# A change to a kernel

A Trainium2 kernel in raw Bass. Each change is traced through the code before it is run; then its result is given, and at the end why.

## The inputs

From the reference program:

~~~python
kernel_name = 'mk_seq_postln_d2_jaxref_r8_4cc7a8'
~~~

The reference program's inputs, by name, type and shape:

~~~text
L0_attn_hidden_states: float32 [1, 2048, 128]
L0_attn_qkv_w: float32 [384, 128]
L0_attn_q_norm_w: float32 [128]
L0_attn_k_norm_w: float32 [128]
L0_attn_lr_proj_w: float32 [12, 128]
L0_attn_lr_proj_b: float32 [12]
L0_attn_w0: float32 [4, 64, 32]
L0_attn_w1: float32 [4, 32, 64]
L0_attn_w2: float32 [4, 64, 32]
L0_ffn_router_w: float32 [8, 128]
L0_ffn_W1: float32 [8, 128, 512]
L0_ffn_b1: float32 [8, 512]
L0_ffn_W2: float32 [8, 512, 128]
L0_ffn_b2: float32 [8, 128]
L1_attn_Wq: float32 [128, 1024]
L1_attn_Wk: float32 [128, 1024]
L1_attn_Wv: float32 [128, 1024]
L1_attn_Wo: float32 [1024, 128]
L1_attn_bo: float32 [128]
L1_ffn_router_DE: float32 [128, 8]
L1_ffn_w1_eDF: float32 [8, 128, 352]
L1_ffn_w3_eDF: float32 [8, 128, 352]
L1_ffn_w2_eFD: float32 [8, 352, 128]
L1_ffn_ws1_DF: float32 [128, 352]
L1_ffn_ws3_DF: float32 [128, 352]
L1_ffn_ws2_FD: float32 [352, 128]
~~~

## The kernel

This version passes the check below. Parts that the changes do not touch are left out, as marked.

~~~python
from contextlib import ExitStack
import numpy as np
import concourse.bass as bass
import concourse.mybir as mybir
F32 = mybir.dt.float32
F32R = mybir.dt.float32r
BF16 = mybir.dt.bfloat16
I32 = mybir.dt.int32
U32 = mybir.dt.uint32
ALU = mybir.AluOpType
ACT = mybir.ActivationFunctionType
AX = mybir.AxisListType
P = 128
LN_EPS = 1e-5
TILE = 256
TP = TILE // P
CREDIT = 1000
class Tick:
    def __init__(self, counter, value, loop=None):
        self.counter, self.value, self.loop = counter, value, loop
# ... lines 21 to 26 left out
        self.book, self.name, self.n = book, name, n
# ... lines 28 to 38 left out
class Counter:
    def __init__(self, book, name, step, credit=CREDIT):
        self.book, self.name, self.step = book, name, step
# ... lines 42 to 46 left out
    def mark(self, instruction):
        instruction.then_inc(self.sem, self.step)
        self.count += self.step
        return Tick(self, self.count, self.book.loop)
class Queue:
    def __init__(self, book, name, engine):
        self.book, self.name, self.engine = book, name, engine
        self.counter = Counter(book, f"done_{name}", 1)
        self.seen = {}
    def wait(self, *ticks):
        for t in ticks:
            if t is None:
                continue
            loop, value = t.loop, t.value
            if loop is not None and not loop.open:
                value += (loop.n - 1) * loop.per(t.counter)
                loop = None
            key = (t.counter, loop)
            if self.seen.get(key, -1) >= value:
                continue
            self.seen[key] = value
            if loop is None:
                self.engine.wait_ge(t.counter.sem, value)
            else:
                self.engine.wait_ge(t.counter.sem, loop.index * loop.per(t.counter) + value)
    def done(self, instruction):
        return self.counter.mark(instruction)
class Book:
    def __init__(self, nc, ctx, known):
        self.nc, self.ctx, self.known, self.found = nc, ctx, known, {}
        self.counters, self.loop, self.events = [], None, {}
# ... lines 78 to 80 left out
    def dma(self, name, credit=CREDIT):
        return Counter(self, name, 16, credit)
    def run(self, name, n, body):
        loop = Loop(self, name, n)
        for q in self.queues:
            q.seen = {k: v for k, v in q.seen.items() if k[1] is None}
        with self.nc.Fori(0, n, 1) as i:
            loop.index, self.loop = i, loop
            self.events[name] = {}
            body(i)
        self.loop = None
        loop.close()
        for q in self.queues:
            q.seen = {k: v for k, v in q.seen.items() if k[1] is None}
def bcast(ap, shape):
    return ap.to_broadcast(list(shape))
class Net:
    def __init__(self, nc, ctx, known, io):
        self.nc, self.ctx, self.io = nc, ctx, io
        self.book = Book(nc, ctx, known)
        self.PE, self.A, self.V, self.G, self.S = self.book.queues
        self.psum = ctx.enter_context(nc.psum_tensor("psum", [P, 8, 512], F32))
        self.scratch = None
    def note(self, key, tick):
        book = self.book
        book.events[book.loop.name][key] = tick
        book.found[("event", book.loop.name, key)] = (tick.counter.name, tick.value - tick.loop.start[tick.counter])
    def prev(self, key):
        book, loop = self.book, self.book.loop
        if ("event", loop.name, key) not in book.known:
            return None
        name, offset = book.known[("event", loop.name, key)]
        counter = next(c for c in book.counters if c.name == name)
        return Tick(counter, loop.start[counter] + offset - loop.per(counter), loop)
# ... lines 115 to 118 left out
    def sb(self, name, shape, dt=F32, ctx=None):
        return (ctx or self.ctx).enter_context(self.nc.sbuf_tensor(name, shape, dt))
class Carry:
    def __init__(self, n, name):
        self.n, self.name, self.now = n, name, {}
    def get(self, key):
        if key in self.now:
            return self.now[key]
        if self.n.book.loop is not None:
            return self.n.prev(key)
        return self.n.book.events.get(self.name, {}).get(key)
# ... lines 130 to 134 left out
    def loop(self, count, body):
# ... lines 136 to 142 left out
def constants(n):
    nc, G = n.nc, n.G
    n.ident = n.sb("ident", [P, P])
# ... lines 146 to 148 left out
    n.before = n.sb("before", [P, P])
    n.eps = n.sb("eps", [P, 4])
# ... lines 151 to 154 left out
    G.wait(ts[-1])
    def keep(t, pattern, base, mult, op=ALU.is_ge, fill=0.0):
        k = G.done(nc.gpsimd.affine_select(out=t, in_=t, pattern=pattern, compare_op=op, fill=fill, base=base,
                                           channel_multiplier=mult))
        G.wait(k)
# ... lines 160 to 167 left out
    n.e_less = n.sb("e_less", [P, 8])
    n.steps = n.sb("steps", [P, 16])
    n.count = n.sb("count", [P, 24])
    for t, step, base in ((n.e_less, 1, -8), (n.steps, TILE, 0), (n.count, 1, 0)):
        i32 = n.sb(f"i32_{base}_{step}", [P, t.shape[1]], I32)
        k = G.done(nc.gpsimd.iota(i32[:, :], pattern=[[step, t.shape[1]]], base=base, channel_multiplier=0))
        G.wait(k)
        n.t_const = G.done(nc.gpsimd.tensor_copy(t[:, :], i32[:, :]))
HEADS, DH, HID, CHUNK = 4, 32, 64, 256
TPC = CHUNK // P
# ... lines 178 to 198 stand in the diff
        N0 = sb("N0", [P, 129])
        aI = sb("aI", [P, len(NS), P])
        wraw = sb("wraw", [P, 3, P])
        lraw = sb("lraw", [12, P])
        w02 = sb("w02", [HID, 2, HEADS, DH])
        nw = sb("nw", [P, 2, P])
        lb = sb("lb", [P, 12])
        d_w = n.book.dma("ttt_weights")
        for dst, src in (
            (wraw[:, :, :], io["L0_attn_qkv_w"].rearrange("(a p) d -> p a d", p=P)),
# ... lines 209 to 212 left out
            (nw[:, 0, :], io["L0_attn_q_norm_w"].rearrange("(a d) -> a d", a=1).to_broadcast([P, P])),
            (nw[:, 1, :], io["L0_attn_k_norm_w"].rearrange("(a d) -> a d", a=1).to_broadcast([P, P])),
# ... lines 215 to 226 left out
        t_wT = A.done(nc.scalar.activation(lwT[:, :], ps[:, 0, 384:396], ACT.Copy))
# ... lines 228 to 232 left out
        t_lb = V.done(nc.vector.tensor_scalar(lb[:, :], lb[:, :], BASE_LR_INV, None, ALU.add))
# ... lines 234 to 237 left out
        def row_norms(w, t_in, out, t_free):
            A.wait(t_in, t_free)
            t_sq = A.done(nc.scalar.activation(sqw[:, :, :], w[:, :, :], ACT.Square))
            PE.wait(t_sq, n.t_b3)
            t_s = PE.done(nc.tensor.matmul(ps[:, 3, 0:2 * HID], n.blocks[:, :], sqw[:, 0:2, :], start=True, stop=True))
            V.wait(t_sq)
            t_r = V.done(nc.vector.tensor_reduce(rs[:, 0:1], sqw[:, 2, :], AX.X, ALU.add))
            A.wait(t_s, t_r)
            t1 = A.done(nc.scalar.activation(out[:, 0:2 * HID], ps[:, 3, 0:2 * HID], ACT.Sqrt))
            return A.done(nc.scalar.activation(out[:, 128:129], rs[:, 0:1], ACT.Sqrt)), t1
        def blocks_of(t_w, t_free):
            V.wait(t_w, t_free)
            t_wb = V.done(nc.vector.tensor_tensor(
                WB[:, :, :, :], bcast(Wc[:, :, :].unsqueeze(2), [P, 3, HEADS, HID]),
                bcast(n.mask4[:, :, :].unsqueeze(1), [P, 3, HEADS, HID]), ALU.mult))
            PE.wait(t_wb)
            for g in range(2):
                t = PE.done(nc.tensor.transpose(ps[:, 7, g * P:(g + 1) * P],
                                                WB[:, 2, 2 * g:2 * g + 2, :].rearrange("p a b -> p (a b)"), n.ident[:, :]))
            A.wait(t, t_free)
            return t_wb, A.done(nc.scalar.activation(W1T[:, :, :].rearrange("p a b -> p (a b)"), ps[:, 7, 0:256], ACT.Copy))
        n.t_b3 = None
        V.wait(t_Wc)
# ... lines 261 to 413 stand in the diff
                                                 W1T[:, g, :], start=(g == 0), stop=(g == 1)))
            V.wait(k)
            yc = y_all[:, bass.ds(c * TPC, TPC), :]
            t_y = V.done(nc.vector.tensor_tensor(yc, ps[:, 2, 0:256].rearrange("p (a b) -> p a b", a=TPC),
                                                 x_all[:, bass.ds(c * TPC, TPC), :], ALU.add))
            V.wait(t_y)
# ... lines 420 to 455 stand in the diff
                    for t in range(TPC):
                        k = nc.tensor.matmul(ps[h * DH:(h + 1) * DH, 3, m * HID:(m + 1) * HID],
                                             lhs[:, t, h * DH:(h + 1) * DH], rhs[:, t * 256 + h * HID:t * 256 + (h + 1) * HID],
# ... lines 459 to 466 stand in the diff
            t = V.done(nc.vector.tensor_reduce(fn[:, :], sqw[:, :, :], AX.X, ALU.add))
            PE.wait(t)
            t = PE.done(nc.tensor.matmul(ps[:, 3, 256:259], n.blocks[:, :], fn[:, :], start=True, stop=True))
            A.wait(t)
            t = A.done(nc.scalar.activation(fn[:, :], ps[:, 3, 256:259], ACT.Sqrt))
            V.wait(t)
            t = V.done(nc.vector.tensor_scalar(fn[:, :], fn[:, :], 1e-7, None, ALU.add))
            V.wait(t)
            t = V.done(nc.vector.reciprocal(fn[:, :], fn[:, :]))
# ... lines 476 to 482 stand in the diff
            A.wait(k01)
            for m, rows in ((0, ps[0:HID, 4, 0:P]), (1, ps[HID:P, 4, 0:P]), (2, ps[0:HID, 6, 0:P])):
                if m == 2:
# ... lines 486 to 491 stand in the diff
                for m in range(3):
                    PE.wait(tXT[m])
                    tA[m] = PE.done(nc.tensor.matmul(ps[:, 4 + m, 0:P], XT[:, m, :], XT[:, m, :], start=True, stop=True))
                for m in range(3):
                    V.wait(tA[m])
                    tAb[m] = V.done(nc.vector.tensor_tensor(Ab[:, m, :], ps[:, 4 + m, 0:P], n.blocks[:, :], ALU.mult))
                for m in range(3):
                    PE.wait(tAb[m])
# ... lines 500 to 505 stand in the diff
                for m in range(3):
                    PE.wait(tG[m], tX[m])
                    k = nc.tensor.matmul(ps[:, 4 + m, 256:256 + HID], Gm[:, m, :], X[:, m, :], start=True, stop=True)
                    if not last:
                        k = nc.tensor.matmul(ps[0:HID, 4 + m, 384:512], X[:, m, :], Gm[:, m, :], start=True, stop=True)
                    k = PE.done(k)
                    if not last:
# ... lines 513 to 518 stand in the diff
            t_r, _ = row_norms(Wn, t_Wn, NR, None)
            V.wait(t_r, t_N0)
            t = V.done(nc.vector.tensor_scalar(NR[:, :], NR[:, :], 1e-5, None, ALU.add))
            V.wait(t)
            t = V.done(nc.vector.reciprocal(NR[:, :], NR[:, :]))
            V.wait(t)
            t = V.done(nc.vector.tensor_tensor(NR[:, :], NR[:, :], N0[:, :], ALU.mult))
# ... lines 526 to 541 stand in the diff
        t = n.V.done(n.nc.vector.bn_stats(stats[:, i, :], y_all[:, i, :]))
    return t
def layer_norm(n, y_all, stats, t_stats, out):
    nc, V, A = n.nc, n.V, n.A
    NT = y_all.shape[1]
    mv, sd = n.mv, n.sd
    V.wait(t_stats)
    for i in range(NT):
        t = V.done(nc.vector.bn_aggr(mv[:, i, :], stats[:, i, :]))
    A.wait(t)
    t = A.done(nc.scalar.activation(sd[:, :], mv[:, :, 1:2].rearrange("p a b -> p (a b)"), ACT.Sqrt, bias=n.eps[:, 1:2]))
    V.wait(t)
    t = V.done(nc.vector.reciprocal(sd[:, :], sd[:, :]))
# ... lines 555 to 559 left out
def transpose_all(n, x_all, xT, t_x, banks=(0, 1)):
    nc, PE, A = n.nc, n.PE, n.A
    PE.wait(t_x)
    free = [None] * len(banks)
    for g in range(x_all.shape[1] // 4):
        k = g % len(banks)
        PE.wait(free[k])
        for i in range(4):
            t = PE.done(nc.tensor.transpose(n.psum[:, banks[k], i * P:(i + 1) * P], x_all[:, 4 * g + i, :], n.ident[:, :]))
        A.wait(t)
        free[k] = A.done(nc.scalar.activation(xT[:, g * 512:(g + 1) * 512], n.psum[:, banks[k], :], ACT.Copy))
    return free[k]
def router(n, xT, rT, t_in, bank):
    nc, PE = n.nc, n.PE
    E = rT.shape[1]
    PE.wait(t_in)
    NT = xT.shape[1] // P
# ... lines 577 to 579 left out
def top_one(n, sb, logits, t_logits):
    nc, V, G = n.nc, n.V, n.G
    NT, E = logits.shape[1:]
# ... lines 583 to 598 left out
def capacity(n, sb, logits, mx, hot, t_mx, t_hot, cap):
    nc, V, A, PE = n.nc, n.V, n.A, n.PE
    NT, E = hot.shape[1:]
    ps = n.psum
# ... lines 603 to 620 left out
    t_hb = V.done(nc.vector.tensor_copy(hotb[:, :, :], hot[:, :, :]))
# ... lines 622 to 631 left out
    for i in range(NT):
# ... lines 633 to 643 left out
        PE.wait(t, t_hb)
# ... lines 645 to 661 left out
def dispatch(n, sb, hot, t_hot, tiles, bank, slots, experts):
    nc, V, PE = n.nc, n.V, n.PE
    NT, E = hot.shape[1:]
    ps = n.psum
# ... lines 666 to 681 left out
    src, d = 0, 1
    while d < NT:
# ... lines 684 to 687 left out
        src, d = 1 - src, 2 * d
# ... lines 689 to 717 left out
def scatter(n, rows, x_all, slots, t_in, name):
    n.G.wait(*t_in)
# ... lines 720 to 723 left out
def gather_add(n, rows, got, slots, t_in, name, base, y_all, stats):
    n.G.wait(*t_in)
    NT = got.shape[1]
# ... lines 727 to 736 left out
class Tiles:
    def __init__(self, n, sb, name, x_rows, y_rows, bank_in, bank_out):
        self.n, self.c = n, Carry(n, name)
        self.x_rows, self.y_rows = (r.rearrange("(t p) d -> p t d", p=P) for r in (x_rows, y_rows))
        self.xt, self.xT, self.yT, self.yt = (sb("tile_" + a, [P, 2, TILE]) for a in ("x", "xT", "yT", "y"))
        self.bank_in, self.bank_out = bank_in, bank_out
        self.d_x = [n.book.dma(f"{name}_x{u}") for u in range(2)]
        self.d_y = [n.book.dma(f"{name}_y{u}") for u in range(2)]
    def load(self, t, u):
        n, c = self.n, self.c
        n.S.wait(c.get(f"in{u}"))
# ... lines 748 to 757 left out
    def turn_out(self, t, u):
# ... lines 759 to 764 left out
        n.A.wait(k, c.get(f"st{u}"))
        k = n.A.done(n.nc.scalar.activation(self.yt[:, u, :], n.psum[:, self.bank_out, TILE:2 * TILE], ACT.Copy))
        c.put("out_free", k)
        n.S.wait(k)
        c.put(f"st{u}", self.d_y[u].mark(n.nc.sync.dma_start(
            self.y_rows[:, bass.ds(t * TP, TP), :], self.yt[:, u, :].rearrange("p (a d) -> p a d", a=TP))))
    def run(self, tiles, experts, prepare_up, prepare_down, up, down):
        def step(t, s, load=True, prep=True, out=True, dn=True):
            if prep:
                e = expert(t + 1)
                self.turn_in(1 - s)
                prepare_up(e, 1 - s)
            if load:
                self.load(t + 3, 1 - s)
            up(s)
            if out:
                self.turn_out(t - 2, s)
            if dn:
                down(1 - s)
            if prep:
                prepare_down(e, 1 - s)
        def expert(t):
            return self.n.nc.vector.value_load(experts[0:1, bass.ds(t, 1)], min_val=0, max_val=self.n.experts - 1)
        for u in range(2):
            self.load(u, u)
        self.turn_in(0)
        e = expert(0)
        prepare_up(e, 0)
        prepare_down(e, 0)
        self.load(2, 0)
        step(0, 0, out=False, dn=False)
        step(1, 1, out=False)
        pairs = (tiles - 6) // 2
        self.c.loop(pairs, lambda i: [step(2 * i + 2 + u, u) for u in range(2)])
        for t in range(2 * pairs + 2, tiles + 2):
            if t < tiles:
                step(t, t % 2, t + 3 < tiles, t + 1 < tiles)
            else:
                self.turn_out(t - 2, t % 2)
                if t == tiles:
                    down(1 - t % 2)
        return [self.c.get(f"st{u}") for u in range(2)]
def relu_experts(n, x_all, y_all, stats, t_x):
    nc, io, PE, A, V, G, S, ps = n.nc, n.io, n.PE, n.A, n.V, n.G, n.S, n.psum
    E, _, F = io["L0_ffn_W1"].shape
    FC = F // P
    NT = x_all.shape[1]
    cap = -(-NT * P * 5 // (4 * E))
    tiles = n.tiles
    with ExitStack() as mem:
        sb = lambda name, shape, dt=F32: n.sb("r_" + name, shape, dt, mem)
# ... lines 816 to 823 left out
        d_s, d_w = n.book.dma("relu_small"), n.book.dma("relu_weights")
        for dst, src in ((rraw[:, :], io["L0_ffn_router_w"]), (b1raw[:, :], io["L0_ffn_b1"]), (b2raw[:, :], io["L0_ffn_b2"])):
            t_s = d_s.mark(nc.sync.dma_start(dst, src))
        for dst, src in ((W1[:, :].rearrange("p (e f) -> p e f", e=E), io["L0_ffn_W1"].rearrange("e p f -> p e f")),
                         (W2[:, :].rearrange("p (g d) -> p g d", d=P), io["L0_ffn_W2"].rearrange("e (c p) d -> p (e c) d", p=P))):
# ... lines 829 to 854 left out
        get, put = tl.c.get, tl.c.put
        S.wait(t_sc)
# ... lines 857 to 866 left out
        def up(u):
            PE.wait(get(f"xT{u}"), get(f"W1{u}"), get(f"h{u}"))
# ... lines 869 to 886 left out
        t_st = tl.run(tiles, experts, prepare_up, prepare_down, up, down)
# ... lines 888 to 891 left out
def softmax_attention(n, x_all, y_all, stats, t_x):
    nc, io, PE, A, V, G, S, ps = n.nc, n.io, n.PE, n.A, n.V, n.G, n.S, n.psum
    NT = x_all.shape[1]
    T = NT * P
    D = 64
    QT = 512
    NU = T // QT
    pairs = io["L1_attn_Wq"].shape[1] // (2 * D)
    scale = 1.0 / float(np.sqrt(D))
# ... lines 901 to 903 left out
    with ExitStack() as mem:
        sb = lambda name, shape, dt=F32: n.sb("a_" + name, shape, dt, mem)
        xT = sb("xT", [P, T])
# ... lines 907 to 924 left out
        def get(key):
            if key in state:
                return state[key]
            if n.book.loop is not None:
                return n.prev(key)
            return n.book.events.get("heads", {}).get(key)
# ... lines 931 to 935 left out
        def load_qkv(pair, par):
            cols = slice(pair * P, (pair + 1) * P) if isinstance(pair, int) else bass.ds(pair * P, P)
            S.wait(get(f"Wq{par}"), get(f"Wk{par}"), get(f"Wv{par}"))
# ... lines 939 to 943 left out
        def load_o(pair, par):
            rows = slice(pair * P, (pair + 1) * P) if isinstance(pair, int) else bass.ds(pair * P, P)
            S.wait(get(f"Wo{par}"))
            put(f"do{par}", d_o[par].mark(nc.sync.dma_start(Wo[:, par, :], io["L1_attn_Wo"][rows, :])))
        def keys_job(par, qt, h, bank):
# ... lines 949 to 957 left out
            G.wait(k, get(f"K{par}"), get("pool_last"))
# ... lines 959 to 971 left out
        def queries_job(par, u, qt, h, bank):
# ... lines 973 to 981 left out
            G.wait(k, get("pool_last"))
# ... lines 983 to 1025 left out
        def weigh(step, par, u, kc):
# ... lines 1027 to 1042 left out
            for q, at, key, op in ((V, slice(POOL, 2 * QT), "addv", nc.vector.tensor_tensor),
                                   (G, slice(0, POOL), "addg", nc.gpsimd.tensor_tensor)):
                q.wait(get(f"exp{buf}"), get(f"{key}"), get(f"sums{u}") if kc == 1 else None)
# ... lines 1046 to 1060 left out
        def reciprocal_job(u, part, bank):
            at = slice(part * P, (part + 1) * P)
# ... lines 1063 to 1085 left out
        A.wait(t_b, t_x)
        t_y = A.done(nc.scalar.activation(y_all[:, :, :], bcast(bo[:, :].unsqueeze(2), [P, NT, P]), ACT.Copy))
        t_xT = transpose_all(n, x_all, xT, t_x, (0, 1, 2, 3))
        PE.wait(t_xT)
# ... lines 1090 to 1102 left out
        ready = dict(state)
# ... lines 1104 to 1106 left out
        def body(i, last):
            units = 2 * NU
            for g in range(units):
# ... lines 1110 to 1112 left out
                ga, gq = ((g + 1) // NU) % 2, (g + 1) % NU
# ... lines 1114 to 1160 left out
        S.wait(ready["dq0"])
# ... lines 1162 to 1171 left out
        for part in range(4):
# ... lines 1173 to 1175 left out
        for qt in range(NU):
# ... lines 1177 to 1179 left out
            at = slice(4 * qt, 4 * qt + 4)
# ... lines 1181 to 1187 left out
def gated_experts(n, x_all, y_all, stats, t_x):
    nc, io, PE, A, V, G, S, ps = n.nc, n.io, n.PE, n.A, n.V, n.G, n.S, n.psum
    E, _, F = io["L1_ffn_w1_eDF"].shape
    FC = -(-F // P)
    FP, FL = FC * P, F - (FC - 1) * P
    NT = x_all.shape[1]
    tiles = n.tiles
    QT = 512
    with ExitStack() as mem:
        sb = lambda name, shape, dt=F32: n.sb("g_" + name, shape, dt, mem)
# ... lines 1198 to 1206 left out
        for part in (w2v[lo:P, :, FC - 1, :], ws2[lo:P, FC - 1, :], ws13[:, :, F:FP], w13s[:, :, :, F:FP]):
            t_pad = V.done(nc.vector.memset(part, 0.0))
        d_w = [n.book.dma(f"gated_weights{i}") for i in range(3)]
        S.wait(t_pad)
        full = (FC - 1) * P
        t_w = [None] * 3
        for part, dst, src in (
            (0, rT[:, :], io["L1_ffn_router_DE"]),
            (1, ws13[:, 0, 0:F], io["L1_ffn_ws1_DF"]), (1, ws13[:, 1, 0:F], io["L1_ffn_ws3_DF"]),
            (1, ws2[:, 0:FC - 1, :], io["L1_ffn_ws2_FD"][0:full, :].rearrange("(c p) d -> p c d", p=P)),
            (1, ws2[0:FL, FC - 1, :], io["L1_ffn_ws2_FD"][full:F, :]),
            (2, w13[:, :, 0, :], io["L1_ffn_w1_eDF"].rearrange("e p f -> p e f")),
# ... lines 1219 to 1224 left out
        xT = sb("xT", [P, NT * P])
        xg = sb("xg", [P, NT, P])
        with ExitStack() as tmp:
            tb = lambda name, shape, dt=F32: n.sb("gr_" + name, shape, dt, tmp)
            gate = tb("gate", [P, NT])
            t_xT = transpose_all(n, x_all, xT, t_x)
# ... lines 1231 to 1235 left out
            G.wait(t)
# ... lines 1237 to 1240 left out
        sg = sb("sg", [P, FC, QT])
        hh = sb("hh", [P, FC, QT])
        def shared(i):
            PE.wait(n.prev("t"), n.prev("h"))
# ... lines 1245 to 1249 left out
            for c in range(FC):
                A.wait(ks[c], n.prev("h"))
# ... lines 1252 to 1255 left out
                V.wait(k, ks[FC + c], n.prev("down"))
                k = V.done(nc.vector.tensor_tensor(hh[:, c, :], ps[:, 3 + c, :], sg[:, c, :], ALU.mult))
            n.note("h", k)
            PE.wait(k, n.prev("y"))
# ... lines 1260 to 1265 left out
            at = bass.ds(i * 4, 4)
# ... lines 1267 to 1270 left out
        sig = sb("sig", [P, FC * TILE])
# ... lines 1272 to 1274 left out
        get, put = tl.c.get, tl.c.put
        S.wait(t_sc)
# ... lines 1277 to 1283 left out
        def up(u):
            PE.wait(get(f"xT{u}"), get(f"w13{u}"), get("gated"))
            hp = ps[:, 0:6, :].rearrange("p b t -> p (b t)")
            at = [3 * u * 512 + b * TILE for b in range(6)]
# ... lines 1288 to 1305 left out
        t_st = tl.run(tiles, experts, prepare_up, prepare_down, up, down)
# ... lines 1307 to 1309 left out
def program(nc, known, io, out, debug=None, start=0):
    with ExitStack() as ctx:
        n = Net(nc, ctx, known, io)
        NT = io["L0_attn_hidden_states"].shape[1] // P
# ... lines 1314 to 1317 left out
        x_all = n.sb("x_all", [P, NT, P])
        y_all = n.sb("y_all", [P, NT, P])
        stats = n.sb("stats", [P, NT, 6])
        n.mv = n.sb("mv", [P, NT, 2])
        n.sd = n.sb("sd", [P, NT])
        n.x_rows = [nc.dram_tensor(f"x_rows{i}", (n.tiles * TILE, P), F32, kind="Internal").ap() for i in range(2)]
        n.y_rows = [nc.dram_tensor(f"y_rows{i}", (n.tiles * TILE, P), F32, kind="Internal").ap() for i in range(2)]
        n.G.wait(n.t_const)
        zero = n.sb("zero", [P, P])
        t = n.G.done(nc.gpsimd.memset(zero[:, :], 0.0))
        d_z = n.book.dma("zero_rows")
        n.A.wait(t)
        for i in range(2):
            n.t_zero = d_z.mark(nc.scalar.dma_start(n.x_rows[i].rearrange("(t p) d -> p t d", p=P),
                                                    bcast(zero[:, :].unsqueeze(1), [P, n.tiles * TP, P])))
        d_in = n.book.dma("x_in")
        src = io["L0_attn_hidden_states"] if not start else debug["x"]
        t_in = d_in.mark(nc.sync.dma_start(x_all[:, :, :], src.rearrange("b (t p) d -> p (b t) d", p=P)))
        n.V.wait(t_in)
        d = n.book.dma("dbg")
        def dump(name, src, t):
            if debug and name in debug:
# ... lines 1340 to 1346 stand in the diff
        n.settle()
        if start < 2:
            t = relu_experts(n, x_all, y_all, stats, t_in)
            t_in = layer_norm(n, y_all, stats, t, x_all)
            dump("x2", x_all, t_in)
        if start < 3:
            t = softmax_attention(n, x_all, y_all, stats, t_in)
            t_in = layer_norm(n, y_all, stats, t, x_all)
            dump("x3", x_all, t_in)
        t = gated_experts(n, x_all, y_all, stats, t_in)
        t_in = layer_norm(n, y_all, stats, t, x_all)
        n.S.wait(t_in, n.t_zero)
        n.S.wait(d.mark(nc.sync.dma_start(out.rearrange("b (t p) d -> p (b t) d", p=P), x_all[:, :, :])))
        return n.book.found
_INS = ['L0_attn_hidden_states', 'L0_attn_qkv_w', 'L0_attn_q_norm_w', 'L0_attn_k_norm_w', 'L0_attn_lr_proj_w',
# ... lines 1362 to 1365 left out
def kernel(**inputs):
# ... lines 1367 to 1370 left out
    for _ in range(2):
        nc = _bacc.Bacc("TRN2", target_bir_lowering=False, num_devices=1)
        io = {name: nc.dram_tensor(f"in_{name}_dram", arrays[f"in_{name}_dram"].shape, F32, kind="ExternalInput").ap()
# ... lines 1374 to 1378 left out
~~~

## The check

Each version is built for the chip and then run in the instruction-level simulator with its race detector on. The run must end, and the outputs must be finite and agree with the reference within bounds. A version can fail by a data race, a semaphore race, a deadlock, NaN or inf, wrong values, a read of memory that it has not written, or a refusal by the build. The simulator fills memory that was never written with NaN and refuses most reads of bytes that still belong to an earlier tile. The race detector takes semaphore waits and drains, with what follows from them, as order. Queue order serves between TensorE's matmuls and transposes, except in the row-tile case below; on another engine it does not order a compute instruction's write after an earlier compute instruction's read, whatever the distance. It also counts as data races, when nothing orders them, two engines on one PSUM bank and 32-partition quadrant, reads included; two matmuls from different row tiles of one tiling mode into one bank and quadrant; and two Pool instructions in which different Q7 cores both read or both write the same 16 partitions, the cores being counted from each operand's start partition. A wait on an engine's compute instruction covers its earlier compute instructions. Most reads of SBUF or PSUM bytes last written under another tensor's name are refused, padding included.

## Change 1, to the kernel above

~~~diff
--- before.py
+++ after.py
@@ -178,21 +178,15 @@
 BASE_LR_INV = float(np.log(np.expm1(0.001)))
 NS = ((4.0848, -6.8946, 2.927), (3.9505, -6.3029, 2.6377), (3.7418, -5.5913, 2.3037),
       (2.8769, -3.1427, 1.2046), (2.8366, -3.0525, 1.2012))
-def ttt_attention(n, x_all, y_all, stats):
+def ttt_attention(n, x_all, y_all, stats, t_x):
     nc, io, PE, A, V, G, S, ps = n.nc, n.io, n.PE, n.A, n.V, n.G, n.S, n.psum
     NT = x_all.shape[1]
     NC = NT // TPC
     with ExitStack() as mem:
         sb = lambda name, shape, dt=F32: n.sb("t_" + name, shape, dt, mem)
-        qT = sb("qT", [P, NT * P])
-        kT = sb("kT", [P, NT * P])
-        vT = sb("vT", [P, NT * P])
-        kl0 = sb("kl0", [P, NT, P])
-        kl2 = sb("kl2", [P, NT, P])
-        vl1 = sb("vl1", [P, NT, P])
+        xT = sb("xT", [P, NT * P])
         wT = sb("wT", [P, 384])
         lwT = sb("lwT", [P, 12])
-        lr = sb("lr", [P, NT * 12])
         Wc = sb("Wc", [P, 3, HID])
         WB = sb("WB", [P, 3, HEADS, HID])
         W1T = sb("W1T", [P, 2, P])
@@ -261,153 +255,142 @@
         A.wait(t_w)
         t_N0, _ = row_norms(Wc, t_Wc, N0, None)
         t_WB, t_W1T = blocks_of(t_Wc, None)
-        xs = sb("xs", [P, TPC, P])
-        xT = sb("xT", [P, TPC * P])
+        t_xT = transpose_all(n, x_all, xT, t_x, (4, 5, 6))
+        PE.wait(t_xT, t_wT)
+        for i in range(NT):
+            k = PE.done(nc.tensor.matmul(ps[:, 2, i * 12:(i + 1) * 12], xT[:, i * P:(i + 1) * P], lwT[:, :], start=True, stop=True))
+        z, s_, w_, w2_, ac, lr = (sb(a, [P, NT * 12]) for a in ("z", "s_", "w_", "w2_", "ac", "lr"))
+        V.wait(k, t_lb)
+        t_z = V.done(nc.vector.tensor_tensor(z[:, :].rearrange("p (a b) -> p a b", a=NT),
+                                             ps[:, 2, 0:NT * 12].rearrange("p (a b) -> p a b", a=NT),
+                                             bcast(lb[:, :].unsqueeze(1), [P, NT, 12]), ALU.add))
+        V.wait(t_z)
+        t = V.done(nc.vector.scalar_tensor_tensor(s_[:, :], z[:, :], -1.0, z[:, :], ALU.mult, ALU.min))
+        A.wait(t)
+        t = A.done(nc.scalar.activation(s_[:, :], s_[:, :], ACT.Sigmoid))
+        V.wait(t)
+        t = V.done(nc.vector.tensor_scalar(w_[:, :], s_[:, :], -1.0, 2.0, ALU.mult, ALU.add))
+        V.wait(t)
+        t = V.done(nc.vector.reciprocal(w_[:, :], w_[:, :]))
+        V.wait(t)
+        t = V.done(nc.vector.tensor_tensor(w_[:, :], w_[:, :], s_[:, :], ALU.mult))
+        V.wait(t)
+        t = V.done(nc.vector.tensor_tensor(w2_[:, :], w_[:, :], w_[:, :], ALU.mult))
+        V.wait(t)
+        t = V.done(nc.vector.tensor_scalar(ac[:, :], w2_[:, :], 1.0 / 17, None, ALU.mult))
+        for k in (15, 13, 11, 9, 7, 5, 3):
+            V.wait(t)
+            t = V.done(nc.vector.scalar_tensor_tensor(ac[:, :], ac[:, :], 1.0 / k, w2_[:, :], ALU.add, ALU.mult))
+        V.wait(t)
+        t = V.done(nc.vector.scalar_tensor_tensor(ac[:, :], ac[:, :], 1.0, w_[:, :], ALU.add, ALU.mult))
+        V.wait(t)
+        t = V.done(nc.vector.tensor_scalar(ac[:, :], ac[:, :], 2.0, None, ALU.mult))
+        V.wait(t)
+        t_lr = V.done(nc.vector.scalar_tensor_tensor(lr[:, :], z[:, :], 0.0, ac[:, :], ALU.max, ALU.add))
+        xTs = sb("xTs", [P, CHUNK])
         sq = sb("sq", [P, TPC, 256])
         qw = sb("qw", [P, TPC, 256])
         vv = sb("vv", [P, TPC, P])
         ss = sb("ss", [P, 4])
         s2 = sb("s2", [P, 16])
-        z = sb("z", [P, 24])
-        s_ = sb("s_", [P, 24])
-        w_ = sb("w_", [P, 24])
-        w2_ = sb("w2_", [P, 24])
-        ac = sb("ac", [P, 24])
-        d_x = n.book.dma("ttt_x")
-        x_rows = io["L0_attn_hidden_states"].rearrange("b (t p) d -> p (b t) d", p=P)
-        def project(c):
-            S.wait(n.prev("x"))
-            t_x = d_x.mark(nc.sync.dma_start(xs[:, :, :], x_rows[:, bass.ds(c * TPC, TPC), :]))
-            PE.wait(t_x, n.prev("xT"))
-            for t in range(TPC):
-                k = PE.done(nc.tensor.transpose(ps[:, 0, t * P:(t + 1) * P], xs[:, t, :], n.ident[:, :]))
-            n.note("x", k)
-            A.wait(k, n.prev("xT_sb"))
-            k = A.done(nc.scalar.activation(xT[:, :], ps[:, 0, 0:256], ACT.Copy))
-            n.note("xT", k)
-            PE.wait(k, n.prev("qk"), n.prev("v"), n.prev("lr"), t_wT)
-            for t in range(TPC):
-                lhs = xT[:, t * P:(t + 1) * P]
-                nc.tensor.matmul(ps[:, 1, t * 256:(t + 1) * 256], lhs, wT[:, 0:256], start=True, stop=True)
-                nc.tensor.matmul(ps[:, 2, t * P:(t + 1) * P], lhs, wT[:, 256:384], start=True, stop=True)
-                k = PE.done(nc.tensor.matmul(ps[:, 3, t * 12:(t + 1) * 12], lhs, lwT[:, :], start=True, stop=True))
-            n.note("xT_sb", k)
-            qk = ps[:, 1, :]
-            A.wait(k, n.prev("sq2"))
-            t_sq = A.done(nc.scalar.activation(sq[:, :, :].rearrange("p a b -> p (a b)"), qk, ACT.Square))
-            V.wait(t_sq, n.prev("qkv_t"), n.prev("lrs"))
-            t_qw = V.done(nc.vector.tensor_tensor(qw[:, :, :].rearrange("p a (m d) -> p a m d", m=2),
-                                                  qk.rearrange("p (a m d) -> p a m d", a=TPC, m=2),
-                                                  bcast(nw[:, :, :].unsqueeze(1), [P, TPC, 2, P]), ALU.mult))
-            n.note("qk", t_qw)
-            t_ss = V.done(nc.vector.tensor_reduce(ss[:, :], sq[:, :, :].rearrange("p a (m d) -> p (a m) d", m=2),
-                                                  AX.X, ALU.add))
-            A.wait(t_qw, t_ss)
-            t_sq2 = A.done(nc.scalar.activation(sq[:, :, :], qw[:, :, :], ACT.Square))
-            V.wait(t_sq2)
-            t_s2 = V.done(nc.vector.tensor_reduce(s2[:, :], sq[:, :, :].rearrange("p a (h d) -> p (a h) d", d=DH),
-                                                  AX.X, ALU.add))
-            n.note("sq2", t_s2)
-            A.wait(t_s2)
-            A.done(nc.scalar.activation(ss[:, :], ss[:, :], ACT.Sqrt, bias=n.eps[:, 0:1], scale=1.0 / P))
-            t_n2 = A.done(nc.scalar.activation(s2[:, :], s2[:, :], ACT.Sqrt))
-            V.wait(t_n2)
-            t = V.done(nc.vector.reciprocal(ss[:, :], ss[:, :]))
-            V.wait(t)
-            rb = bcast(ss[:, :].unsqueeze(2), [P, 4, 4])
-            s2v = s2[:, :].rearrange("p (g h) -> p g h", h=4)
-            t = V.done(nc.vector.tensor_tensor(s2v, s2v, rb, ALU.mult))
-            V.wait(t)
-            t = V.done(nc.vector.tensor_scalar(s2[:, :], s2[:, :], 1e-5, None, ALU.add))
-            V.wait(t)
-            t = V.done(nc.vector.reciprocal(s2[:, :], s2[:, :]))
-            V.wait(t)
-            t = V.done(nc.vector.tensor_tensor(s2v, s2v, rb, ALU.mult))
-            V.wait(t)
-            qwh = qw[:, :, :].rearrange("p a (h d) -> p (a h) d", d=DH)
-            t_qk = V.done(nc.vector.tensor_tensor(qwh, qwh, bcast(s2[:, :].unsqueeze(2), [P, 16, DH]), ALU.mult))
-            t_z = V.done(nc.vector.tensor_tensor(z[:, :].rearrange("p (a b) -> p a b", a=TPC),
-                                                 ps[:, 3, 0:24].rearrange("p (a b) -> p a b", a=TPC),
-                                                 bcast(lb[:, :].unsqueeze(1), [P, TPC, 12]), ALU.add))
-            n.note("lr", t_z)
-            V.wait(t_z)
-            t = V.done(nc.vector.scalar_tensor_tensor(s_[:, :], z[:, :], -1.0, z[:, :], ALU.mult, ALU.min))
-            A.wait(t)
-            t = A.done(nc.scalar.activation(s_[:, :], s_[:, :], ACT.Sigmoid))
-            V.wait(t)
-            t = V.done(nc.vector.tensor_scalar(w_[:, :], s_[:, :], -1.0, 2.0, ALU.mult, ALU.add))
-            V.wait(t)
-            t = V.done(nc.vector.reciprocal(w_[:, :], w_[:, :]))
-            V.wait(t)
-            t = V.done(nc.vector.tensor_tensor(w_[:, :], w_[:, :], s_[:, :], ALU.mult))
-            V.wait(t)
-            t = V.done(nc.vector.tensor_tensor(w2_[:, :], w_[:, :], w_[:, :], ALU.mult))
-            V.wait(t)
-            t = V.done(nc.vector.tensor_scalar(ac[:, :], w2_[:, :], 1.0 / 17, None, ALU.mult))
-            for k in (15, 13, 11, 9, 7, 5, 3):
+        qTs, kTs, vTs = (sb(a, [P, CHUNK]) for a in ("qTs", "kTs", "vTs"))
+        k0s, k2s, v1s = (sb(f"{a}s", [P, TPC, P]) for a in ("k0", "k2", "v1"))
+        def project(c, ev, prev, t_bank, t_used):
+            def turn():
+                G.wait(prev("used_xT"))
+                ev["xTs"] = G.done(nc.gpsimd.tensor_copy(xTs[:, :], xT[:, bass.ds(c * CHUNK, CHUNK)]))
+            def products():
+                PE.wait(ev["xTs"], t_wT, *t_bank())
+                for t in range(TPC):
+                    lhs = xTs[:, t * P:(t + 1) * P]
+                    k1 = PE.done(nc.tensor.matmul(ps[:, 1, t * 256:(t + 1) * 256], lhs, wT[:, 0:256], start=True, stop=True))
+                    k2 = PE.done(nc.tensor.matmul(ps[:, 2, t * P:(t + 1) * P], lhs, wT[:, 256:384], start=True, stop=True))
+                ev["used_xT"] = k2
+                A.wait(k1, prev("s2"))
+                ev["sq"] = A.done(nc.scalar.activation(sq[:, :, :].rearrange("p a b -> p (a b)"), ps[:, 1, :], ACT.Square))
+                A.wait(k2, prev("turned"), prev("scaled"))
+                ev["vv"] = A.done(nc.scalar.activation(vv[:, :, :].rearrange("p a b -> p (a b)"), ps[:, 2, 0:256], ACT.Copy))
+                V.wait(ev["sq"], prev("turned"), prev("scaled"))
+                ev["qw"] = V.done(nc.vector.tensor_tensor(qw[:, :, :].rearrange("p a (m d) -> p a m d", m=2),
+                                                          ps[:, 1, :].rearrange("p (a m d) -> p a m d", a=TPC, m=2),
+                                                          bcast(nw[:, :, :].unsqueeze(1), [P, TPC, 2, P]), ALU.mult))
+            def squares():
+                ev["ss"] = V.done(nc.vector.tensor_reduce(ss[:, :], sq[:, :, :].rearrange("p a (m d) -> p (a m) d", m=2), AX.X, ALU.add))
+                A.wait(ev["qw"], ev["ss"])
+                ev["sq2"] = A.done(nc.scalar.activation(sq[:, :, :], qw[:, :, :], ACT.Square))
+            def roots():
+                V.wait(ev["sq2"])
+                ev["s2"] = V.done(nc.vector.tensor_reduce(s2[:, :], sq[:, :, :].rearrange("p a (h d) -> p (a h) d", d=DH), AX.X, ALU.add))
+                A.wait(ev["s2"])
+                A.done(nc.scalar.activation(ss[:, :], ss[:, :], ACT.Sqrt, bias=n.eps[:, 0:1], scale=1.0 / P))
+                ev["n2"] = A.done(nc.scalar.activation(s2[:, :], s2[:, :], ACT.Sqrt))
+            def scales():
+                V.wait(ev["n2"])
+                t = V.done(nc.vector.reciprocal(ss[:, :], ss[:, :]))
                 V.wait(t)
-                t = V.done(nc.vector.scalar_tensor_tensor(ac[:, :], ac[:, :], 1.0 / k, w2_[:, :], ALU.add, ALU.mult))
-            V.wait(t)
-            t = V.done(nc.vector.scalar_tensor_tensor(ac[:, :], ac[:, :], 1.0, w_[:, :], ALU.add, ALU.mult))
-            V.wait(t)
-            t = V.done(nc.vector.tensor_scalar(ac[:, :], ac[:, :], 2.0, None, ALU.mult))
-            V.wait(t, n.prev("lrs"))
-            lrc = ac[:, :]
-            t_lr = V.done(nc.vector.scalar_tensor_tensor(w_[:, :], z[:, :], 0.0, lrc, ALU.max, ALU.add))
-            A.wait(n.prev("qkv_t"), n.prev("lrs"))
-            t_v = A.done(nc.scalar.activation(vv[:, :, :].rearrange("p a b -> p (a b)"), ps[:, 2, 0:256], ACT.Copy))
-            n.note("v", t_v)
-            l4 = w_[:, :].rearrange("p (a h j) -> p a h j", a=TPC, j=3)
-            G.wait(t_lr, t_qk, t_v)
-            for j, src, dst in ((0, qw[:, :, P:256], kl0), (2, qw[:, :, P:256], kl2), (1, vv[:, :, :], vl1)):
-                t_g = G.done(nc.gpsimd.tensor_tensor(
-                    dst[:, bass.ds(c * TPC, TPC), :].rearrange("p a (h d) -> p a h d", d=DH),
-                    src.rearrange("p a (h d) -> p a h d", d=DH),
-                    bcast(l4[:, :, :, j:j + 1], [P, TPC, HEADS, DH]), ALU.mult))
-            n.note("lrs", t_g)
-            PE.wait(t_qk, t_v, n.prev("tr"))
-            for m in range(3):
-                for t in range(TPC):
-                    src = vv[:, t, :] if m == 2 else qw[:, t, m * P:(m + 1) * P]
-                    at = (m * TPC + t) * P
-                    k = PE.done(nc.tensor.transpose(ps[:, 4 + at // 512, at % 512:at % 512 + P], src, n.ident[:, :]))
-            n.note("qkv_t", k)
-            A.wait(k)
-            A.done(nc.scalar.activation(qT[:, bass.ds(c * CHUNK, CHUNK)], ps[:, 4, 0:256], ACT.Copy))
-            A.done(nc.scalar.activation(kT[:, bass.ds(c * CHUNK, CHUNK)], ps[:, 4, 256:512], ACT.Copy))
-            n.note("tr", A.done(nc.scalar.activation(vT[:, bass.ds(c * CHUNK, CHUNK)], ps[:, 5, 0:256], ACT.Copy)))
-        V.wait(t_lb)
-        n.book.run("project", NC, project)
-        kTs, vTs = sb("kTs", [P, CHUNK]), sb("vTs", [P, CHUNK])
-        k0s, k2s, v1s = (sb(f"{a}s", [P, TPC, P]) for a in ("k0", "k2", "v1"))
-        sig, hb, sg, hd, dg, dh, v1, u = (sb(a, [P, 512]) for a in ("sig", "hb", "sg", "hd", "dg", "dh", "v1", "u"))
-        sigq, tq, hq = (sb(a, [P, 512]) for a in ("sigq", "tq", "hq"))
+                rb = bcast(ss[:, :].unsqueeze(2), [P, 4, 4])
+                s2v = s2[:, :].rearrange("p (g h) -> p g h", h=4)
+                t = V.done(nc.vector.tensor_tensor(s2v, s2v, rb, ALU.mult))
+                V.wait(t)
+                t = V.done(nc.vector.tensor_scalar(s2[:, :], s2[:, :], 1e-5, None, ALU.add))
+                V.wait(t)
+                t = V.done(nc.vector.reciprocal(s2[:, :], s2[:, :]))
+                V.wait(t)
+                t = V.done(nc.vector.tensor_tensor(s2v, s2v, rb, ALU.mult))
+                G.wait(t)
+                qwh = qw[:, :, :].rearrange("p a (h d) -> p (a h) d", d=DH)
+                ev["qk"] = G.done(nc.gpsimd.tensor_tensor(qwh, qwh, bcast(s2[:, :].unsqueeze(2), [P, 16, DH]), ALU.mult))
+            def rates():
+                l4 = lr[:, bass.ds(c * (TPC * 12), TPC * 12)].rearrange("p (a h j) -> p a h j", a=TPC, j=3)
+                G.wait(t_lr, ev["qk"], ev["vv"], *t_used())
+                for j, src, dst in ((0, qw[:, :, P:256], k0s), (2, qw[:, :, P:256], k2s), (1, vv[:, :, :], v1s)):
+                    t_g = G.done(nc.gpsimd.tensor_tensor(
+                        dst[:, :, :].rearrange("p a (h d) -> p a h d", d=DH), src.rearrange("p a (h d) -> p a h d", d=DH),
+                        bcast(l4[:, :, :, j:j + 1], [P, TPC, HEADS, DH]), ALU.mult))
+                ev["scaled"] = t_g
+            def transposes():
+                PE.wait(ev["qk"], ev["vv"], *t_bank())
+                for m in range(3):
+                    for t in range(TPC):
+                        src = vv[:, t, :] if m == 2 else qw[:, t, m * P:(m + 1) * P]
+                        bank, at = ((0, 0), (0, 256), (2, 256))[m]
+                        k = PE.done(nc.tensor.transpose(ps[:, bank, at + t * P:at + (t + 1) * P], src, n.ident[:, :]))
+                ev["turned"] = k
+            def features():
+                A.wait(ev["turned"], *t_used())
+                A.done(nc.scalar.activation(qTs[:, :], ps[:, 0, 0:256], ACT.Copy))
+                A.done(nc.scalar.activation(kTs[:, :], ps[:, 0, 256:512], ACT.Copy))
+                ev["ready"] = A.done(nc.scalar.activation(vTs[:, :], ps[:, 2, 256:512], ACT.Copy))
+            return turn, products, squares, roots, scales, rates, transposes, features
+        sig, gb, hb, db, sg, hd, dg, dh, v1, u = (sb(a, [P, 512]) for a in ("sig", "gb", "hb", "db", "sg", "hd", "dg", "dh", "v1", "u"))
+        sigq, gq, uq, hq = (sb(a, [P, 512]) for a in ("sigq", "gq", "uq", "hq"))
         X = sb("X", [P, 3, HID])
         XT = sb("XT", [P, 3, P])
         Ab, T1, Gm = (sb(a, [P, 3, P]) for a in ("Ab", "T1", "Gm"))
         fn = sb("fn", [P, 3])
-        d_s = n.book.dma("ttt_stage")
-        t_xt0 = V.done(nc.vector.memset(XT[:, :, :], 0.0))
-        def stage(c):
-            for dst, src in ((kTs[:, :], kT[:, bass.ds(c * CHUNK, CHUNK)]), (vTs[:, :], vT[:, bass.ds(c * CHUNK, CHUNK)]),
-                             (k0s[:, :, :], kl0[:, bass.ds(c * TPC, TPC), :]), (k2s[:, :, :], kl2[:, bass.ds(c * TPC, TPC), :]),
-                             (v1s[:, :, :], vl1[:, bass.ds(c * TPC, TPC), :])):
-                t = d_s.mark(nc.sync.dma_start(dst, src))
-            return t
-        def forward(c, b, t_free0, t_free1, t_free2):
-            PE.wait(t_free0, t_free1, b["WB"])
+        V.done(nc.vector.memset(XT[:, :, :], 0.0))
+        last_scan = {}
+        def prev(key):
+            return n.prev(key) if n.book.loop is not None else n.book.events.get("scan", {}).get(key)
+        def forward_products(t_ready):
+            PE.wait(prev("WB"), t_ready, prev("X5"))
             for m in range(2):
                 for g in range(2):
-                    t = PE.done(nc.tensor.matmul(ps[:, m, g * 256:(g + 1) * 256],
+                    t = PE.done(nc.tensor.matmul(ps[:, 5 + m, g * 256:(g + 1) * 256],
                                                  WB[:, m, 2 * g:2 * g + 2, :].rearrange("p a b -> p (a b)"),
-                                                 qT[:, bass.ds(c * CHUNK, CHUNK)], start=True, stop=True))
-            A.wait(t, b["sigq"])
-            t_sq = A.done(nc.scalar.activation(sigq[:, :], ps[:, 0, :], ACT.Sigmoid))
-            V.wait(t_sq, b["tq"])
-            t_t = V.done(nc.vector.tensor_tensor(tq[:, :], ps[:, 0, :], sigq[:, :], ALU.mult))
-            V.wait(t_t, b["hq"])
-            t_h = V.done(nc.vector.tensor_tensor(hq[:, :], ps[:, 1, :], tq[:, :], ALU.mult))
-            PE.wait(t_h, t_free2, b["W1T"])
+                                                 qTs[:, :], start=True, stop=True))
+            A.wait(t, prev("hq"))
+            A.done(nc.scalar.activation(sigq[:, :], ps[:, 5, :], ACT.Sigmoid))
+            A.done(nc.scalar.activation(gq[:, :], ps[:, 5, :], ACT.Copy))
+            t_q = A.done(nc.scalar.activation(uq[:, :], ps[:, 6, :], ACT.Copy))
+            return t, t_q
+        def gate_job(t_q):
+            G.wait(t_q, prev("o"))
+            t = G.done(nc.gpsimd.tensor_tensor(gq[:, :], gq[:, :], sigq[:, :], ALU.mult))
+            G.wait(t)
+            return G.done(nc.gpsimd.tensor_tensor(hq[:, :], uq[:, :], gq[:, :], ALU.mult))
+        def forward_output(c, t_h, t_bank):
+            PE.wait(t_h, t_bank, prev("W1T"))
             for t in range(TPC):
                 for g in range(2):
                     k = PE.done(nc.tensor.matmul(ps[:, 2, t * P:(t + 1) * P], hq[:, g * 256 + t * P:g * 256 + (t + 1) * P],
@@ -420,36 +403,38 @@
             for t in range(TPC):
                 t_st = V.done(nc.vector.bn_stats(stats[:, bass.ds(c * TPC + t, 1), :].rearrange("p a s -> p (a s)"),
                                                  y_all[:, bass.ds(c * TPC + t, 1), :].rearrange("p a d -> p (a d)")))
-            return t_h, k, t_st
+            return k, t_y, t_st
         def update(c):
-            PE.wait(n.prev("stage"), n.prev("hq"), n.prev("y"), n.prev("WB"))
+            ev = {}
+            PE.wait(prev("ready"), prev("y"), prev("WB"))
+            tk = [None] * 3
             for m, lhs in ((0, kTs), (1, kTs), (2, vTs)):
                 for t in range(TPC):
                     k = nc.tensor.matmul(ps[:, m, t * 256:(t + 1) * 256], lhs[:, t * P:(t + 1) * P],
                                          WB[:, m].rearrange("p h i -> p (h i)"), start=True, stop=True)
-                tk = PE.done(k)
-                if m == 0:
-                    A.wait(tk)
-                    t_sig = A.done(nc.scalar.activation(sig[:, :], ps[:, 0, :], ACT.Sigmoid))
-                if m == 1:
-                    A.wait(tk)
-                    t_hb = A.done(nc.scalar.activation(hb[:, :], ps[:, 1, :], ACT.Copy))
+                tk[m] = PE.done(k)
+            A.wait(tk[0])
+            t_sig = A.done(nc.scalar.activation(sig[:, :], ps[:, 0, :], ACT.Sigmoid))
+            A.wait(tk[1])
+            t_hb = A.done(nc.scalar.activation(hb[:, :], ps[:, 1, :], ACT.Copy))
+            A.wait(tk[2])
+            t_db = A.done(nc.scalar.activation(db[:, :], ps[:, 2, :], ACT.Copy))
             V.wait(t_sig)
             t_sg = V.done(nc.vector.tensor_tensor(sg[:, :], ps[:, 0, :], sig[:, :], ALU.mult))
-            G.wait(t_sg, t_hb)
-            t_hid = G.done(nc.gpsimd.tensor_tensor(hd[:, :], sg[:, :], hb[:, :], ALU.mult))
             V.wait(t_sg)
             t_v1 = V.done(nc.vector.scalar_tensor_tensor(v1[:, :], sg[:, :], -1.0, sig[:, :], ALU.add, ALU.mult))
-            V.wait(tk, t_hb)
-            t_dh = V.done(nc.vector.tensor_tensor(dh[:, :], ps[:, 2, :], sg[:, :], ALU.mult))
-            t_dg = V.done(nc.vector.tensor_tensor(dg[:, :], ps[:, 2, :], hb[:, :], ALU.mult))
+            V.wait(t_hb, t_db)
+            t_dg = V.done(nc.vector.tensor_tensor(dg[:, :], db[:, :], hb[:, :], ALU.mult))
             V.wait(t_v1)
             t_u = V.done(nc.vector.tensor_tensor(u[:, :], sg[:, :], v1[:, :], ALU.subtract))
             V.wait(t_u)
             t_dga = V.done(nc.vector.tensor_tensor(dg[:, :], dg[:, :], u[:, :], ALU.mult))
-            fb = {"WB": None, "W1T": n.prev("W1T"), "sigq": n.prev("hq"), "tq": n.prev("hq"), "hq": n.prev("y")}
-            t_h, t_o, t_st = forward(c, fb, t_sg, t_hb, t_dg)
-            PE.wait(n.prev("X5"))
+            G.wait(t_sg, t_hb, t_db)
+            t_dh = G.done(nc.gpsimd.tensor_tensor(dh[:, :], db[:, :], sg[:, :], ALU.mult))
+            t_hid = G.done(nc.gpsimd.tensor_tensor(hd[:, :], sg[:, :], hb[:, :], ALU.mult))
+            t_q, t_qa = forward_products(None)
+            t_h = gate_job(t_qa)
+            PE.wait(prev("X5"))
             for m, lhs, rhs, tr in ((1, k2s, dh, t_dh), (2, v1s, hd, t_hid), (0, k0s, dg, t_dga)):
                 PE.wait(tr)
                 for h in range(HEADS):
@@ -459,8 +444,9 @@
                                              start=(t == 0), stop=(t == 1), tile_position=(0, h * DH))
             t_gr = PE.done(k)
             grads = ps[:, 3, 0:192].rearrange("p (m i) -> p m i", m=3)
-            S.wait(t_gr)
-            n.note("stage", stage(c + 1))
+            out = {}
+            parts = list(project(c + 1, ev, prev, lambda: (t_sg, t_hb, t_db, out["y"]), lambda: (t_gr, t_q)))
+            parts.pop(0)()
             A.wait(t_gr)
             t = A.done(nc.scalar.activation(sqw[:, :, :], grads, ACT.Square))
             V.wait(t)
@@ -476,7 +462,7 @@
             V.wait(t)
             t_X = V.done(nc.vector.tensor_tensor(X[:, :, :], grads, bcast(fn[:, :].unsqueeze(2), [P, 3, HID]), ALU.mult))
             n.t_b3 = t_X
-            PE.wait(t_X)
+            PE.wait(t_X, t_qa)
             tX, tXT = [t_X] * 3, [None] * 3
             k01 = PE.done(nc.tensor.transpose(ps[:, 4, 0:P], X[:, 0:2, :].rearrange("p a b -> p (a b)"), n.ident[:, :]))
             k2 = PE.done(nc.tensor.transpose(ps[0:HID, 6, 0:P], X[:, 2, :], n.ident[:, :]))
@@ -486,6 +472,8 @@
                     A.wait(k2)
                 tXT[m] = A.done(nc.scalar.activation(XT[0:HID, m, :], rows, ACT.Copy))
             tXT[0] = tXT[1]
+            k_o, t_y, t_st = forward_output(c, t_h, t_db)
+            out["y"] = t_y
             for it, (_, cb, cc) in enumerate(NS):
                 last = it == len(NS) - 1
                 tA, tAb, tT, tAA, tG = ([None] * 3 for _ in range(5))
@@ -500,6 +488,8 @@
                     tAA[m] = PE.done(nc.tensor.matmul(ps[:, 4 + m, P:2 * P], Ab[:, m, :], Ab[:, m, :], start=True, stop=True))
                     V.wait(tAb[m])
                     tT[m] = V.done(nc.vector.scalar_tensor_tensor(T1[:, m, :], Ab[:, m, :], cb, aI[:, it, :], ALU.mult, ALU.add))
+                if parts:
+                    parts.pop(0)()
                 for m in range(3):
                     V.wait(tAA[m], tT[m])
                     tG[m] = V.done(nc.vector.scalar_tensor_tensor(Gm[:, m, :], ps[:, 4 + m, P:2 * P], cc, T1[:, m, :], ALU.mult, ALU.add))
@@ -513,6 +503,8 @@
                         A.wait(k)
                         tX[m] = A.done(nc.scalar.activation(X[:, m, :], ps[:, 4 + m, 256:256 + HID], ACT.Copy))
                         tXT[m] = A.done(nc.scalar.activation(XT[0:HID, m, :], ps[0:HID, 4 + m, 384:512], ACT.Copy))
+                if it >= 3:
+                    parts.pop(0)()
             V.wait(k)
             t_Wn = V.done(nc.vector.tensor_tensor(Wn[:, :, :], ps[:, 4:7, 256:256 + HID], Wc[:, :, :], ALU.add))
             n.note("X5", t_Wn)
@@ -526,16 +518,19 @@
             V.wait(t)
             V.done(nc.vector.tensor_tensor(Wc[:, 0:2, :], Wn[:, 0:2, :], NR[:, 0:128].rearrange("p (a b) -> p a b", a=2), ALU.mult))
             t = V.done(nc.vector.tensor_scalar(Wc[:, 2, :], Wn[:, 2, :], NR[:, 128:129], None, ALU.mult))
-            t_wb, t_w1t = blocks_of(t, t_o)
-            for key, tick in (("WB", t_wb), ("W1T", t_w1t), ("hq", t_h), ("y", t_st)):
+            t_wb, t_w1t = blocks_of(t, k_o)
+            assert not parts
+            ev.update(WB=t_wb, W1T=t_w1t, hq=t_h, y=t_y, o=k_o, st=t_st)
+            for key, tick in ev.items():
                 n.note(key, tick)
+        ev = {}
+        for part in project(0, ev, lambda key: None, lambda: (), lambda: ()):
+            part()
         n.settle()
-        t_s0 = stage(0)
-        PE.wait(t_s0)
         n.book.run("scan", NC - 1, update)
-        last = n.book.events["scan"]
-        return forward(NC - 1, {"WB": last["WB"], "W1T": last["W1T"], "sigq": last["hq"], "tq": last["hq"], "hq": last["y"]},
-                       last["y"], last["stage"], last["hq"])[2]
+        t_q, t_qa = forward_products(prev("ready"))
+        t_h = gate_job(t_qa)
+        return forward_output(NC - 1, t_h, prev("y"))[2]
 def row_stats(n, y_all, stats, t, eng_wait=True):
     n.V.wait(t)
     for i in range(y_all.shape[1]):
@@ -1340,7 +1335,7 @@
                 n.S.wait(t)
                 n.S.wait(d.mark(nc.sync.dma_start(debug[name].rearrange("(t p) d -> p t d", p=P), src[:, :, :])))
         if start < 1:
-            t = ttt_attention(n, x_all, y_all, stats)
+            t = ttt_attention(n, x_all, y_all, stats, t_in)
             dump("y1", y_all, t)
             t_in = layer_norm(n, y_all, stats, t, x_all)
             dump("x1", x_all, t_in)
~~~

### Trace

1. The hunks in order.
- Signature and allocations: `t_x` is added. `qT`, `kT`, `vT`, `kl0`, `kl2`, `vl1` and the old `lr` go, and `xT = sb("xT", [P, NT * P])` comes.
- Main hunk, first half: `transpose_all(n, x_all, xT, t_x, (4, 5, 6))` fills `xT`. Learning rates for all tiles go through bank 2, and `lr` is computed once. `project` becomes eight closures using `xTs`, banks 0, 1 and 2, and GpSimd for a copy, the q/k scaling and the rates.
- Main hunk, second half: the staging DMAs go. The forward products move to banks 5 and 6, with gate work on GpSimd.
- `update`: adds `db`, moves `dh` to GpSimd, and creates parts for chunk c+1.
- Newton-Schulz loop: pops the parts. Events are noted in bulk.
- Tail: `project(0, ...)` runs before `n.settle()`. The caller passes `t_in`.

2. Allocation. Five NT*P-wide buffers go net (six out, one in), against six small ones added. No space sum is needed.

3. Count of parts. `project` returns eight. `parts.pop(0)()` takes `turn` ahead of the loop, leaving seven. With `len(NS)` = 5:
- it 0 pops `products`, it 1 `squares`, it 2 `roots`;
- it 3 pops `scales` in the middle and `rates` at the end;
- it 4 pops `transposes` and `features`.

Seven are popped, so `assert not parts` holds. `out["y"]` is set before it 0 evaluates the lambda, so there is no KeyError.

4. Banks inside the scan. `update` writes banks 0, 1 and 2 after `prev("ready"), prev("y"), prev("WB")`.
- Bank 1's last reader is the `qw` product on VectorE. `WB` is a later VectorE tick, and a wait covers that engine's earlier instructions.
- Bank 0's and bank 2's ScalarE readers end at `ready`.
- `products` writes banks 1 and 2 after `(t_sg, t_hb, t_db, out["y"])`, which are the last readers of banks 0, 1 and 2.
- `sq` (ScalarE) and `qw` (VectorE) both read bank 1, and `V.wait(ev["sq"], ...)` separates them.
- `transposes` writes bank 2 columns 256:512 after `ev["vv"]`, the ScalarE read of that bank.

These close.

5. Banks 5 and 6. `forward_products` waits `prev("X5")`, the VectorE read of banks 4 to 6. The new orthogonalisation starts with `PE.wait(t_X, t_qa)`, and `t_qa` is ScalarE's last read of banks 5 and 6. Closed.

6. SBUF reuse in the scan.
- `k0s`, `k2s`, `v1s` are rewritten after `t_gr`. `qTs` is rewritten after `t_q`, and `kTs`, `vTs` after the earlier PE work that these ticks cover.
- `vv` and `qw` wait for `turned` and `scaled`.
- `s2` is read by GpSimd in `qk`. VectorE's next write of `s2` follows its wait on `prev("scaled")`, a later GpSimd tick.
- `gq` and `uq` wait `prev("hq")`, and `hq` waits `prev("o")`.

Closed.

7. Legality on GpSimd. `xTs`, `xT`, `gq`, `sigq`, `uq`, `hq`, `db`, `sg`, `qw`, `s2` and `lr` are all SBUF. None is PSUM, which the Trainium skill's PSUM page forbids to GpSimd. Closed.

8. The first call, `project(0, ev, lambda key: None, lambda: (), lambda: ())`. Question: who orders GpSimd's copy after `xT` is filled? `turn` does `G.wait(prev("used_xT"))`. Here `prev` returns None, and `Queue.wait` has `if t is None: continue`, so no wait is emitted. Next comes `nc.gpsimd.tensor_copy(xTs[:, :], xT[:, bass.ds(c * CHUNK, CHUNK)])` with c = 0, reading `xT[:, 0:256]`.

9. The writer is ScalarE in `transpose_all`: `nc.scalar.activation(xT[:, g * 512:(g + 1) * 512], ...)`. At g = 0 it writes columns 0:512, which contain the read. The tick `t_xT` is waited only by `PE.wait(t_xT, t_wT)`. Between `transpose_all` and `turn`, the lines at that spot are all printed, and none is a `G.wait`. The GpSimd wait on `t_lr` stands in `rates`, after the copy. A wait in an unprinted earlier line could not name a tick that `transpose_all` has not yet made. `n.settle()` comes after all eight parts. The engines run independent streams, so nothing orders the read after the write: a read-write race on 128 partitions × 256 columns.

10. Could later trips be spared? In the scan, `turn` comes after `settle()` and a real `prev("used_xT")`, so `xT` is complete there. Only chunk 0 is exposed. Without the order GpSimd would very likely copy bytes not yet written, since it has only the constants and the zero fill ahead of it, while ScalarE must wait for the load of x and for the transposes.

11. A second place in the same call. `products` waits `ev["xTs"], t_wT` and an empty `t_bank()`. It then writes `ps[:, 2, t * P:(t + 1) * P]`, columns 0:128 at t = 0. The learning-rate sum on VectorE reads `ps[:, 2, 0:NT * 12]` in `t_z`, after `V.wait(k, t_lb)`. TensorE never waits `t_z` before `products`. `xTs` does not carry `t_z` either, because GpSimd waited for nothing. This is a second race: matmul writes against VectorE's read of the same bank and the same columns. The Trainium skill's PSUM page says such a TensorE/VectorE pairing is a hardware error and is not arbitrated.

12. The rest of the first call: `rates` waits `t_lr, ev["qk"], ev["vv"]`. `features` waits `ev["turned"]`. `transposes` in bank 2 waits `ev["vv"]`. These are ordered.

13. Weighing. The missing order on `xT` stands on every schedule, and the copy comes first in time; the bank 2 conflict backs it. The unordered pair is the cause, and the race detector is on. The forecast is a data race, with NaN or an unwritten read as the alternative report.

Verdict before the run: it fails with a data race (chance of passing: 3 in 100).

### Result

The version read memory that it had not written, or went out of bounds.

~~~text
RuntimeError: Attempt to read data for sbuf tensor t_xT (id: 24) accessed memory that's uninitialized
~~~

## Trying a fix

Steps 8 and 9 found this fault: sbuf tensor `t_xT` (id 24) is the `xT` that GpSimd copies for chunk 0 before ScalarE fills it. The repair supplies `t_xT` to GpSimd there. Step 11 is the same slip in bank 2, so `products` also gets `t_z`.

~~~diff
--- before.py
+++ after.py
@@ -525,5 +525,6 @@
                 n.note(key, tick)
         ev = {}
-        for part in project(0, ev, lambda key: None, lambda: (), lambda: ()):
+        G.wait(t_xT)
+        for part in project(0, ev, lambda key: None, lambda: (t_z,), lambda: ()):
             part()
         n.settle()
~~~

The tick `t_xT` is the last ScalarE copy of `transpose_all`, so waiting for it covers every column of `xT`. TensorE now writes bank 2 only after VectorE's read behind `t_z`. Both ticks are made before the new waits and depend on nothing in `project`, so no deadlock arises. No space or parts count changes. The steady scan appears ordered through its carried ticks; the remaining risk is a fault there, or in a left-out line, that the first message hid. Chance of passing: 86 in 100.

The patched version passed the check.

The run confirms that the two waits together pass the check; the patched version was not run on a chip. It cures the fault: chunk 0's copy now follows every write of `xT`. The `t_z` half closes a conflict visible in the code, but no run tested it alone. Both waits stand before the scan and give up no part of the change.

## Why change 1 failed

The deciding rule comes from the code and the Trainium skill's overview: engines have separate instruction streams, ordered only by semaphores, and `Queue.wait` emits nothing for a None tick. Before the change GpSimd did not read `xT`: ScalarE wrote it and TensorE read it after `PE.wait(k, ...)`. On a chip the copy could take stale bytes into the first chunk's projections, so a run could be harmed too (not run).

The trace in hindsight. Step 13 went wrong in the kind of failure it chose. Steps 8 to 10 reached the pair, and step 10 even said GpSimd "would very likely copy bytes not yet written". Step 13 then chose the race because "the race detector is on" and offered the unwritten read only as "the alternative report", without using step 10's own comparison of arrival times. The check's text lists a read of memory that the version has not written among the failures. `xT` is a new tensor whose first write awaits a load and transposes, while GpSimd has only constants and the zero fill printed ahead; that order of arrival pointed to a refused read of unwritten memory.

Step 11's second fault stands in the code: `t_bank` is empty in the first call, so TensorE does not wait `t_z` there. The patched version closes it with `lambda: (t_z,)`. Waiting for `t_xT` would not have closed it, because `t_z` comes later than that tick. No run shows this fault by itself.

To carry over. When a helper's waits come from a `prev` that returns None on the first call, list which waits remain for each engine and ask whether the producer can have written at all by then. If the reader has almost nothing ahead of it and the buffer is new, expect a refused read of unwritten memory rather than a race report.
